# A change to a kernel

A Trainium2 kernel in raw Bass. Each change is traced through the code before it is run; then its result is given, and at the end why.

## The inputs

From the reference program:

~~~python
kernel_name = 'mk_gnn_ffn_d1_gnn_r8_7a94a8'
_drawn_inputs = setup_inputs
def setup_inputs(seed: int=0):
    np.random.seed(seed)
    _w = jnp.asarray
    def _rec_inputs():
        import jax
        import jax.numpy as jnp
        _gk = jax.random.key(seed)
        x = -0.0003713 + 1 * jax.random.normal(jax.random.fold_in(_gk, 1), (6250, 256), jnp.float32)
        src = jax.random.randint(jax.random.fold_in(_gk, 2), (100000,), 0, 6250, jnp.int32)
        dst = jnp.minimum((6250 * jax.random.uniform(jax.random.fold_in(_gk, 3), (100000,)) ** 2.0).astype(jnp.int32), 49999)
        _o = jnp.argsort(dst, stable=True)
        src = src[_o]
        dst = dst[_o]
        return (x, src, dst)
    x, src, dst = _rec_inputs()
    def _L0_gnn_setup():
        import jax, jax.numpy as jnp
        import numpy as np
        N, E, D_IN, D_OUT = (6250, 200000, 256, 256)
        key = jax.random.key(seed)
        k1, k2, k3, k4, k5, k6 = jax.random.split(key, 6)
        x = jax.random.normal(k1, (N, D_IN), dtype=jnp.float32)
        edge_index = jax.random.randint(k2, (2, E), 0, N, dtype=jnp.int64)
        s = 1.0 / np.sqrt(D_IN)
        W1 = jax.random.uniform(k3, (D_OUT, D_IN), minval=-s, maxval=s, dtype=jnp.float32)
        b1 = jax.random.uniform(k4, (D_OUT,), minval=-s, maxval=s, dtype=jnp.float32)
        W2 = jax.random.uniform(k5, (D_OUT, D_IN), minval=-s, maxval=s, dtype=jnp.float32)
        b2 = jax.random.uniform(k6, (D_OUT,), minval=-s, maxval=s, dtype=jnp.float32)
        return {'x': x, 'W1': W1, 'b1': b1, 'W2': W2, 'b2': b2, 'edge_index': edge_index}
    _L0_gnn_all = _L0_gnn_setup()
    _L0_gnn_in = {k: v for k, v in _L0_gnn_all.items() if k in ('W1', 'b1', 'W2', 'b2')}
    del _L0_gnn_all
    def _L0_ffn_setup():
        import jax, jax.numpy as jnp
        import numpy as np
        B, S, D, H, E, K = (8, 1024, 256, 1024, 8, 2)
        key = jax.random.key(seed)
        ks = jax.random.split(key, 7)
        s_in = 1.0 / np.sqrt(D)
        s_hid = 1.0 / np.sqrt(H)
        return {'x': jax.random.normal(ks[0], (B, S, D), dtype=jnp.float32), 'Wg': jax.random.uniform(ks[1], (E, D), jnp.float32, -s_in, s_in), 'bg': jax.random.uniform(ks[2], (E,), jnp.float32, -s_in, s_in), 'W1': jax.random.uniform(ks[3], (E, H, D), jnp.float32, -s_in, s_in), 'b1': jax.random.uniform(ks[4], (E, H), jnp.float32, -s_in, s_in), 'W2': jax.random.uniform(ks[5], (E, D, H), jnp.float32, -s_hid, s_hid), 'b2': jax.random.uniform(ks[6], (E, D), jnp.float32, -s_hid, s_hid)}
    _L0_ffn_all = _L0_ffn_setup()
    _L0_ffn_in = {k: v for k, v in _L0_ffn_all.items() if k in ('Wg', 'bg', 'W1', 'b1', 'W2', 'b2')}
    del _L0_ffn_all
    return {'x': x, 'src': src, 'dst': dst, 'L0_gnn_W1': _L0_gnn_in['W1'], 'L0_gnn_b1': _L0_gnn_in['b1'], 'L0_gnn_W2': _L0_gnn_in['W2'], 'L0_gnn_b2': _L0_gnn_in['b2'], 'L0_ffn_Wg': _L0_ffn_in['Wg'], 'L0_ffn_bg': _L0_ffn_in['bg'], 'L0_ffn_W1': _L0_ffn_in['W1'], 'L0_ffn_b1': _L0_ffn_in['b1'], 'L0_ffn_W2': _L0_ffn_in['W2'], 'L0_ffn_b2': _L0_ffn_in['b2']}
def setup_inputs(seed=0):
    import zlib
    import numpy as np
    out = dict(_drawn_inputs(seed))
    spreads = {}
    factors = {'L0_ffn_b1': 6.405, 'L0_ffn_b2': 5.036}
    for name, (base, spread) in spreads.items():
        noise = np.random.default_rng([zlib.crc32(name.encode()), seed]).standard_normal(out[name].shape)
        drawn = base * np.exp(spread * noise) if base else spread * noise
        out[name] = jnp.asarray(drawn.astype(out[name].dtype))
    for name, factor in factors.items():
        out[name] = (out[name] * factor).astype(out[name].dtype)
    return out
~~~

## The kernel

This version passes the check below. Parts that the changes do not touch are left out, as marked.

~~~python
from contextlib import ExitStack
import concourse.bass as bass
from concourse import mybir
ALU = mybir.AluOpType
ACT = mybir.ActivationFunctionType
AX = mybir.AxisListType
F32 = mybir.dt.float32
F16 = mybir.dt.float16
I32 = mybir.dt.int32
ENG = mybir.EngineType
P = 128
N = 6250
# ... lines 13 to 18 left out
EDGES = 100000
# ... lines 20 to 26 left out
EP = 125
EC = EDGES // EP
COLS = [128, 176, 240, 256]
NG = len(COLS)
COL0 = [sum(COLS[:g]) for g in range(NG + 1)]
HALVES = 2
UNIT = HALVES * P
UNITS = [-(-EP * c // UNIT) for c in COLS]
UNIT0 = [sum(UNITS[:g]) for g in range(NG + 1)]
CH = [HALVES * u for u in UNITS]
SEGS = [-(-(u + NT - 1) // 8) * 8 for u in UNITS]
SEG0 = [sum(SEGS[:g]) for g in range(NG + 1)]
RUN = SEGS[0:NG - 1] + [UNITS[NG - 1] + NT - 1]
ALL = SEG0[NG - 1] + RUN[NG - 1]
CHMAX, UMAX, SMAX = max(CH), max(UNITS), max(SEGS)
COUNTS = 1023
assert SEG0[NG] <= COUNTS
RU = 8
BACK = 4
WIDE = 16
BW = NT + 1
TH = WIDE // 2 * BW
RT = [c // WIDE for c in COLS]
RT0 = [sum(RT[:g]) for g in range(NG + 1)]
# ... lines 51 to 57 stand in the diff
QUAD = 4
SEG_BANKS = (0, 1, 2, 3, 6, 7)
# ... lines 60 to 66 stand in the diff
def parts_of(span):
    a, b = 8 * span // 100, 42 * span // 100
    return (0, a), a + LAG + 1, (a + LAG + 2, b), b + LAG + 1, (b + LAG + 2, span - FAR + LAG)
COUNT, START, RANK, WHERE, PLACE = zip(*(parts_of(n - 16) for n in SEGS[0:NG - 1]))
TABLE = [(r[1] + 6, r[1] + 10, r[1] + 14, n - 15, n - 11, n - 7) for r, n in zip(RANK, SEGS)]
SELF = (4, 118)
PAIRS = -(-NT // 2)
STEPS = 2 * PAIRS + 4
def blocks_of(p):
    return range(2 * p, min(2 * p + 2, NT))
def added_in(t):
    return 2 * (t // 2) + 5
FIRST = UNITS[NG - 1] - 3
DRAIN = FIRST + NT + 18
TINY = 1e-30
assert SELF[1] + 4 <= FIRST
UE = U * E
CHUNK = [0, 14, 35, 42, 49]
NCH = len(CHUNK) - 1
LATE = 35
TC = 7
RX = 3
NA = 10
RING3 = SEG0[NG - 1] + FIRST
# ... lines 91 to 123 left out
def share(window, total, k):
    a, b = window
    if not a <= k < b:
        return range(0)
    return range(total * (k - a) // (b - a), total * (k - a + 1) // (b - a))
def gnn_moe(nc, x, xt, src, dst, gw1t, gw2t, gb1, gb2, wgt, bg, w1, b1, w2, b2, out):
# ... lines 130 to 134 left out
    with ExitStack() as ctx:
        def sb(name, shape, dt=F32):
            return ctx.enter_context(nc.sbuf_tensor(name, shape, dt))
        def sem(name):
            return ctx.enter_context(nc.semaphore(name))
# ... lines 140 to 144 left out
        before = sb("before", [P, P])
# ... lines 146 to 182 left out
        val1 = take(EC)
        blk2 = take16(2 * EC).rearrange("p (c r) -> p c r", r=2)
        val1_2 = take16(2 * COLS[0]).rearrange("p (c r) -> p c r", r=2)
        val2_2 = take16(2 * EC).rearrange("p (c r) -> p c r", r=2)
# ... lines 187 to 204 left out
        src_i, dst_i, tmp_i = (arena[:, shared + k * EC:shared + (k + 1) * EC].bitcast(I32) for k in range(3))
        assert shared + 3 * EC <= room[0]
# ... lines 207 to 263 left out
        prob_a = take(COLS_A).rearrange("p (k t) -> p k t", k=K)
        consumed, base_a, limit = take(E), take(E), take(E)
        taken = both_of[:, 0:FB * E].rearrange("p (t e) -> p t e", e=E)
        tok_ai = [gotx[0][:, i * COLS_A:(i + 1) * COLS_A].bitcast(I32) for i in range(3)]
        ge_a = gotx[1].bitcast(F16)[:, 0:NA * E].rearrange("p (j e) -> p j e", e=E)
        ge_an = gotx[1][:, NA * E // 2:NA * E // 2 + NA]
        pidx, oidx = take(SC, I32), take(SC, I32)
        gidx = take(SC, I32)
        texp = take(TILES, I32)
        gstage, sstage, pstage = (take(2 * TT, I32).rearrange("p (b n) -> p b n", b=2) for _ in range(3))
        weight = take(2 * TT).rearrange("p (b n) -> p b n", b=2)
        prob_rows = take(P)
        assert room[0] <= free_to, (room[0], free_to)
        w1b = agg[:, 0:2 * DK * H].rearrange("p (b k h) -> p b k h", b=2, k=DK)
        a = 2 * DK * H
        w2b = agg[:, a:a + 2 * HB * D].rearrange("p (b k d) -> p b k d", b=2, k=HB)
        a += 2 * HB * D
        b2b = agg[:, a:a + 2 * D].rearrange("p (b d) -> p b d", b=2)
        a += 2 * D
        b1b = agg[:, a:a + 2 * HB].rearrange("p (b k) -> p b k", b=2)
        a += 2 * HB
        xg = agg[:, a:a + 2 * TT * D].rearrange("p (b n d) -> p b n d", b=2, n=TT)
        FREED = -(-a // W)
        FREED_X = -(-(a + 2 * TT * D) // W)
# ... lines 288 to 293 stand in the diff
        s_mm, s_y = (sem(n) for n in ("linear_done", "y_copied"))
        s_xt = [sem(f"xt_in{i}") for i in range(NB)]
        s_yst = [sem(f"y_stored{b}") for b in range(3)]
        s_ones = sem("row_ones")
        s_v = sem("vector_steps")
        s_oho, s_ohf, s_s0 = (sem(n) for n in (
            "block_onehots", "block_onehots_used", "starts_ready"))
        s_ta, s_tb, s_ma, s_mb, s_c3, s_where = (sem(n) for n in (
            "ranks_a", "ranks_b", "picked_a", "picked_b", "starts_kept", "positions_ready"))
        s_q, s_c, s_vd, s_va, s_pt, s_ple = (sem(n) for n in (
            "onehots_q", "onehots_c", "scaled_by_vector", "scaled_by_scalar", "tile_placed", "group_placed"))
        s_ge, s_e1, s_unit, s_e3, s_low, s_rowtab, s_lane, s_e6, s_laneT, s_e8, s_tab = (sem(n) for n in (
            "steps_ready", "segment_blocks", "segment_units", "segment_bounds", "bounds_kept", "rows_listed",
            "lanes_listed", "lanes_turned", "lanesT_kept", "lanes_picked", "tables_ready"))
        s_row = [sem(f"rows_in{r}") for r in range(RU)]
        s_units, s_free, s_oh16, s_oh, s_agg, s_sum = (sem(n) for n in ("units_in", "units_free", "onehot16_ready", "onehot_ready", "segment_multiplied", "segment_summed"))
        s_w1s, s_w1c, s_mm1, s_add1, s_bias = (sem(n) for n in (
            "w1_summed", "w1_centred", "self_done", "self_added", "bias_added"))
        s_xT1 = [sem(f"xt_pair_in{b}") for b in range(2)]
        s_h, s_nm2, s_sq2, s_std2, s_xn2, s_tr2, s_xT2 = (sem(n) for n in ("h_ready", "less_mean2", "squared2", "std2", "normed2", "transposed2", "xT2_ready"))
        s_rs2 = sem("scales2")
        s_gate, s_gadd, s_texp = sem("gates_done"), sem("gates_read"), sem("tile_experts")
        s_xst = [sem(f"xtab_stored{u}") for u in range(U)]
        s_xa = [sem(f"xtab_a_stored{u}") for u in range(U)]
        s_dif, s_exp = sem("difference"), sem("exp_done")
        s_tot, s_sums, s_qx, s_cx, s_qv, s_cv, s_px, s_pl = (sem(n) for n in (
            "totals_e", "totals_summed", "onehots_qx", "onehots_cx", "onehots_qv", "onehots_cv", "tile_placed_x", "placed_e"))
        s_gidx, s_route, s_kept = sem("gather_routed"), sem("routed"), sem("first_totals_kept")
        s_pass = sem("passed")
        s_gst, s_sst = sem("gather_staged"), sem("scatter_staged")
        s_g2, s_sc2 = [sem(f"tokens_in{b}") for b in (0, 1)], [sem(f"tokens_out{b}") for b in (0, 1)]
        s_w1, s_w2 = [sem(f"w1_in{b}") for b in (0, 1)], [sem(f"w2_in{b}") for b in (0, 1)]
        s_ft, s_fx, s_fh, s_fr, s_fy, s_fo = (sem(n) for n in (
            "ffn_transposed", "ffn_xT", "ffn_hidden", "ffn_relu", "ffn_out", "ffn_biased"))
        s_prob, s_pT, s_prow, s_ptab = (sem(n) for n in ("weights_ready", "weights_turned", "weight_rows", "weights_stored"))
        s_pst, s_pg, s_fb = sem("weights_staged"), [sem(f"weights_in{b}") for b in (0, 1)], sem("ffn_unweighted")
        s_out = sem("h_stored")
        xt_cols = xt.rearrange("(k p) n -> p k n", p=P)
        x_v = x[0:(NT - 1) * P, :].rearrange("(t p) d -> p t d", p=P)
# ... lines 333 to 338 stand in the diff
            return (j * TC, 0, NA) if j < TA else ((j - TA) * TC, NA, SC)
        def hidden_bank(j, m):
            return bank[1 + (j * HB + m) % 3] if isinstance(j, int) and j < NA else bank[1 + m % 4]
        def out_bank(j, b):
            return bank[7] if isinstance(j, int) and j < NA else bank[5 + b]
        def loaded(eng, table, a, n, top_value):
            _, at = nc.values_load_multi_w_load_instructions(
                table[0:1, a:a + n], engines=[eng], min_val=0, max_val=top_value,
                skip_runtime_bounds_check_because="the table's own making bounds it")
            return at
        block = ctx.enter_context(nc.Block())
        @block.sync
        def _(sp):
            sp.dma_start(src_i[0:EP, :], src.rearrange("(p c) -> p c", p=EP)).then_inc(s_src, 16)
            sp.dma_start(dst_i[0:EP, :], dst.rearrange("(p c) -> p c", p=EP)).then_inc(s_dst, 16)
            def store_y(j):
                n = min(4, NT - 4 * j)
                sp.wait_ge(s_y, 4 * j + n)
                b = j % 3
                sp.dma_start(y_v[:, 4 * j:4 * j + n, :], ybuf[:, 4 * b:4 * b + n, :]).then_inc(s_yst[b], 16)
            for i in range(NB):
                full = U if i < NB - 1 else U - 1
                sp.dma_start(node[:, i * U:i * U + full, :], x_v[:, i * U:i * U + full, :]).then_inc(s_x[i], 16)
                if i == 0:
# ... lines 363 to 373 left out
            sp.dma_start(gb[:, 0], gb1.rearrange("(a n) -> a n", a=1).to_broadcast([P, D])).then_inc(s_w, 16)
            sp.dma_start(gb[:, 1], gb2.rearrange("(a n) -> a n", a=1).to_broadcast([P, D])).then_inc(s_w, 16)
            store_y(4)
            sp.dma_start(gate_w[:, :, :], wgt.rearrange("p (k e) -> p k e", e=E)).then_inc(s_w, 16)
            sp.dma_start(gate_b[:, :], bg.rearrange("(a n) -> a n", a=1).to_broadcast([P, E])).then_inc(s_w, 16)
# ... lines 379 to 383 left out
            def free(v):
                g = max(g for g in G if UNIT0[g] <= v)
                k = v - UNIT0[g]
                if k % 16 == 0:
                    sp.wait_ge(s_tab, g + 1)
                    sp.sem_inc(s_pass)
                    done[:] = [n_segs & COUNTS for n_segs in loaded(ENG.SP, until[g % 2], k, min(16, UNITS[g] - k), 2 * SEG0[NG])]
                sp.wait_ge(s_agg, done[k % 16] if k < UNITS[g] - 1 else SEG0[g] + RUN[g])
                sp.sem_inc(s_free)
            done = []
            for v in range(UNIT0[NG]):
                sp.wait_ge(s_row[v % RU], 16 * HALVES * (v // RU + 1))
                sp.sem_inc(s_units)
# ... lines 397 to 404 left out
            def weights(j, b, first):
                e = sp.value_load(texp[0:1, bass.ds(j, 1)], min_val=0, max_val=E - 1)
                new = 1
                if not first:
# ... lines 409 to 411 left out
                    sp.sem_inc(s_pass)
# ... lines 413 to 415 left out
                if not first:
                    sp.wait_ge(s_fo, j - 1)
                    sp.sem_inc(s_pass)
                sp.dma_start(w2b[:, b].rearrange("p k d -> p (k d)"),
                             w2[bass.ds(e, 1)].rearrange("e p n -> (e p) n"), cond=new).then_inc(s_w2[b], 16)
                sp.dma_start(b2b[:, b], b2[bass.ds(e, 1), :].to_broadcast([P, D]), cond=new).then_inc(s_w2[b], 16)
# ... lines 422 to 435 left out
            sp.sem_inc(s_pass)
# ... lines 437 to 444 left out
        def _(pool):
# ... lines 446 to 449 left out
            pool.memset(xT[:, NB - 1, :, N - (NB - 1) * U * P:U * P], 0.0).then_inc(s_tail0, 1)
            pool.memset(ones[:, :], 1.0).then_inc(s_const, 1)
            pool.memset(ones16[:, :], 1.0).then_inc(s_const, 1)
            pool.memset(eps[:, :], EPS).then_inc(s_const, 1)
            pool.memset(zeros[:, :], 0.0).then_inc(s_const, 1)
            pool.memset(s0[:, 0:2], 0.0).then_inc(s_const, 1)
            pool.memset(prod0[:, 0:2], 0.0).then_inc(s_const, 1)
            count_up(iota[:, :], [[1, P + 1]])
            count_up(iota_c[:, :], [[1, 512]])
            count_up(lanes16[:, :], [[1, P]], 1)
            count_up(part[:, 0:1], [[1, 1]], 0, 1)
            count_up(part[:, 1:2], [[1, 1]], P, 1)
            count_up(part[:, 2:3], [[1, 1]], 1, 1)
            pool.wait_ge(s_const, 12)
            def triangle(tile, of, op, a, down_lanes):
                pool.affine_select(out=tile, in_=of, compare_op=op, fill=0.0, base=0,
                                   pattern=[[a, P]], channel_multiplier=down_lanes).then_inc(s_const, 1)
            triangle(ident[:, :], ones[:, :], ALU.is_equal, -1, 1)
            triangle(tri16[:, :], ones16[:, :], ALU.is_gt, 1, -1)
            triangle(rem16[:, :], ones16[:, :], ALU.is_ge, -1, 1)
            triangle(before[:, :], ones[:, :], ALU.is_gt, 1, -1)
            count_up(down[:, :], [[-1, E]], E)
            def means(i):
# ... lines 473 to 478 stand in the diff
                pool.memset(agg3[:, at, 0:D], 0.0).then_inc(s_clear, 1)
# ... lines 480 to 485 stand in the diff
                pool.wait_ge(s_yst[b], 16 * (5 if b == 0 else 4))
            pool.memset(rows[:, :, :, D:W], 1.0).then_inc(s_ones, 1)
            for g in G:
                pool.wait_ge(s_rowtab, g + 1)
                for k in range(UNITS[g]):
                    v = UNIT0[g] + k
                    if v >= RU:
                        pool.wait_ge(s_free, v - RU + 1)
                    for h in range(HALVES):
                        c = HALVES * k + h
                        pool.indirect_dma_start(out=rows[:, v % RU, h, 0:D], out_offset=None, in_=ytab[:, :],
                                                in_offset=bass.IndirectOffsetOnAxis(ap=rowidx[g % 2][:, c:c + 1], axis=0)).then_inc(s_row[v % RU], 16)
            for u in range(U):
                pool.wait_ge(s_xa[u], 16 * (FB // U))
            pool.wait_ge(s_h, FREED_X)
            def fetch(j, b, wait):
                pool.wait_ge(s_gst, j + 1)
                if wait:
                    pool.wait_ge(s_ft, j - 1)
                pool.sem_inc(s_pass)
                table = xtab_a if isinstance(j, int) and j < NA else xtab
                for n in range(TT):
                    pool.indirect_dma_start(out=xg[:, b, n, :], out_offset=None, in_=table[:, :],
                                            in_offset=bass.IndirectOffsetOnAxis(ap=gstage[:, b, n:n + 1], axis=0)).then_inc(s_g2[b], 16)
            def fetch_weights(j, b):
                table = ptab_a if isinstance(j, int) and j < NA else ptab
                pool.wait_ge(s_pst, j + 1)
                pool.sem_inc(s_pass)
# ... lines 514 to 516 left out
            def deliver(j, b, landed):
# ... lines 518 to 521 left out
                pool.sem_inc(s_pass)
# ... lines 523 to 560 left out
        def _(act):
# ... lines 562 to 566 left out
            def squares(t):
                if t >= BY_DVE * U:
                    act.wait_ge(s_lma, t + 1 - BY_DVE * U)
# ... lines 570 to 572 left out
            def roots(i):
                act.wait_ge(s_sqx, (i + 1) * U)
                at = slice(i * U, (i + 1) * U)
# ... lines 576 to 583 left out
            def spread(t):
                if BY_DVE * U <= t + 2 < NT:
# ... lines 586 to 589 left out
            def scaled_column(g, c):
                j, u = PT0[g] + c // PC, c % PC
                if u == 0:
# ... lines 593 to 595 left out
                    act.sem_inc(s_pass)
                at = slice(COL0[g] + c, COL0[g] + c + 1)
                act.activation(val[j % PB][0:EP, u, 0, :], ohq[j % PB][0:EP, u, :], ACT.Copy, scale=val1[0:EP, at]).then_inc(s_va, 1)
            for t in range(AHEAD):
                spread(t)
            for t in range(NT + 1):
# ... lines 602 to 605 left out
                for c in share(FIRST_PLACED, COLS[0], t + 1):
# ... lines 607 to 613 left out
            def turned_in(p):
                if p >= 2:
                    act.wait_ge(s_mm1, p - 1)
                first = 2 * p * P
                n = min(2 * P, N - first)
                act.dma_start(turned2[:, p % 2, :, 0:n], xt_cols[:, :, first:first + n]).then_inc(s_xT1[p % 2], 16)
# ... lines 620 to 627 left out
            def roots_h(i):
                act.wait_ge(s_sq2, (i + 1) * U)
                at = slice(i * U, (i + 1) * U)
# ... lines 631 to 703 left out
            for g in G:
                for k in range(RUN[g]):
# ... lines 706 to 708 left out
                    if g < 3:
                        for c in share(PLACE[g], COLS[g + 1], k):
                            scaled_column(g + 1, c)
                    else:
                        for t in share(SELF, STEPS, k - LAG):
# ... lines 714 to 730 left out
            for j in range(NA):
# ... lines 732 to 756 left out
                for m in share(TAKEN, TX, j):
# ... lines 758 to 772 left out
        def _(pe):
            pe.wait_ge(s_const, 15)
            def count_tile(s, t):
                j = OH0[s] + t
                pe.wait_ge(s_oho, j + 1)
                tile = oh[j % OHB]
                pe.matmul(rank_a[0:1, 0:TH], ones16[0:EP, 0:1], tile[0:EP, 0:TH], start=(t == 0), stop=(t == RT[s] - 1), skip_group_check=True)
                mm = pe.matmul(rank_b[0:1, 0:TH], ones16[0:EP, 0:1], tile[0:EP, TH:2 * TH], start=(t == 0), stop=(t == RT[s] - 1), skip_group_check=True)
                mm.then_inc(s_ohf, 1)
            def rank_part(s, t):
                last = t == RT[s]
                if t == 0:
# ... lines 785 to 787 left out
                    pe.matmul(rank_a[0:EP, 0:TH], ones[0:1, 0:EP], s0[0:1, 2:2 + TH], start=True, stop=False, skip_group_check=True)
                    pe.matmul(rank_b[0:EP, 0:TH], ones[0:1, 0:EP], s0[0:1, 2 + TH:2 + 2 * TH], start=True, stop=False, skip_group_check=True)
                j = OH0[s] + RT[s] + t
                if not last:
                    pe.wait_ge(s_oho, j + 1)
                for half, (b, s_done, s_got) in enumerate(((rank_a, s_ta, s_ma), (rank_b, s_tb, s_mb))):
                    at = slice(half * TH, (half + 1) * TH)
                    if t > 0:
                        pe.wait_ge(s_got, RT0[s] + t)
                        mm = pe.matmul(b[0:EP, 0:TH], rem16[0:EP, 0:EP], oh[(j - 1) % OHB][0:EP, at], start=False, stop=last, skip_group_check=True)
                        if half == 1:
                            mm.then_inc(s_ohf, 1)
                    if not last:
                        pe.matmul(b[0:EP, 0:TH], tri16[0:EP, 0:EP], oh[j % OHB][0:EP, at], start=False, stop=False, skip_group_check=True).then_inc(s_done, 1)
            def place_ends(start, g):
                mm = pe.matmul(placed[:, :], zeros[0:EP, 0:P], iota_c[0:EP, :], start=start, stop=not start, skip_group_check=True)
                if not start:
                    mm.then_inc(s_ple, 1)
            def place(g, c):
# ... lines 807 to 816 left out
                for v in range(2):
                    mm = pe.matmul(placed[:, v * 256:v * 256 + CH[g]], val[j % PB][0:EP, u, v, :], ohc[j % PB][0:EP, u, 0:CH[g]],
# ... lines 819 to 823 left out
            def segment_blocks(s):
                pe.wait_ge(s_ge, s + 1)
                if s > 0:
                    pe.wait_ge(s_tab, s)
                pe.matmul(misc[:, 0:SEGS[s]], ones[0:NT, :], ge_seg[0:NT, 0:SEGS[s]], start=True, stop=True, skip_group_check=True)
                pe.matmul(misc[:, SMAX:SMAX + UNITS[s]], ones[0:NT, :], ge_unit[0:NT, 0:UNITS[s]], start=True, stop=True, skip_group_check=True).then_inc(s_e1, 1)
            def segment_bounds(s):
                pe.wait_ge(s_unit, s + 1)
                pe.matmul(misc[:, 0:SEGS[s]], step_b[0:NT, :], ge_seg[0:NT, 0:SEGS[s]], start=True, stop=True, skip_group_check=True)
                pe.matmul(misc[:, SMAX:SMAX + SEGS[s]], own_b[0:NT, :], ge_seg[0:NT, 0:SEGS[s]], start=True, stop=True, skip_group_check=True).then_inc(s_e3, 1)
            def lanes_turned(s):
                pe.wait_ge(s_lane, s + 1)
                pe.wait_ge(s_low, s + 1)
                for h in range(HALVES):
                    mm = pe.transpose(misc[0:UNITS[s], h * P:(h + 1) * P], lane1.rearrange("p (u h) -> p u h", h=HALVES)[:, 0:UNITS[s], h], ident[:, :])
                mm.then_inc(s_e6, 1)
            def lanes_picked(s):
                pe.wait_ge(s_laneT, s + 1)
                for h in range(HALVES):
                    mm = pe.matmul(misc[:, h * SMAX:h * SMAX + SEGS[s]], laneT[0:UNITS[s], h, :], picked[0:UNITS[s], 0:SEGS[s]], start=True, stop=True, skip_group_check=True)
                mm.then_inc(s_e8, 1)
            def y_part(t):
                i, u = divmod(t, U)
                if t == 0:
                    pe.wait_ge(s_w2c, 1)
                if u == 0:
                    pe.wait_ge(s_xt[i], 16)
                if t >= 4:
                    pe.wait_ge(s_y, t - 3)
                for k in range(DK):
# ... lines 854 to 869 stand in the diff
                if t == 36:
                    segment_bounds(0)
                for c in share(FIRST_PLACED, COLS[0], t):
                    place(0, c)
            lanes_turned(0)
            lanes_picked(0)
            pe.wait_ge(s_ones, 1)
            pe.wait_ge(s_y, NT)
            def self_part(t):
                if t % 2 == 0 and t >= 4:
                    p = t // 2 - 2
                    if p == 0:
                        pe.wait_ge(s_w1c, 2)
                    pe.wait_ge(s_xT1[p % 2], 16 * (p // 2 + 1))
                    if p >= 2:
                        pe.wait_ge(s_add1, 2 * (p - 1))
                    for u, n in enumerate(blocks_of(p)):
                        for k in range(DK):
                            mm = pe.matmul(bank[4 + p % 2][:, u * D:(u + 1) * D], turned2[:, p % 2, k, u * P:(u + 1) * P], gw[:, 0, k, :],
                                           start=(k == 0), stop=(k == DK - 1))
                    mm.then_inc(s_mm1, 1)
            def weight_sums():
                pe.wait_ge(s_w, 16 * 7)
                for k in range(DK):
                    pe.matmul(bank[5][:, 0:D], ones[:, :], gw[:, 0, k, :], start=(k == 0), stop=(k == DK - 1))
                for k in range(DK):
                    mm = pe.matmul(bank[5][:, D:D + E], ones[:, :], gate_w[:, k, :], start=(k == 0), stop=(k == DK - 1))
# ... lines 897 to 951 left out
            def beside(g, k):
                if g < 3:
                    s = g + 1
                    for t in share(COUNT[g], RT[s], k):
                        count_tile(s, t)
                    for t in share(RANK[g], RT[s] + 1, k):
                        rank_part(s, t)
                    if k == TABLE[g][0]:
                        segment_blocks(s)
# ... lines 961 to 966 left out
                else:
                    if k == 0:
                        weight_sums()
                    for t in share(SELF, STEPS, k):
                        self_part(t)
                    tail(k - FIRST)
            def placed_beside(g, k):
                if g < 3:
                    for c in share(PLACE[g], COLS[g + 1], k):
                        place(g + 1, c)
            for g in G:
                for k in range(RUN[g]):
                    n = SEG0[g] + k
                    if k == 0:
                        pe.wait_ge(s_tab, g + 1)
                        pe.sem_inc(s_pass)
# ... lines 983 to 1008 left out
            def turn(j, b, half, first):
                pe.wait_ge(s_g2[b], (half + 1) * 16 * TT)
                if not first:
# ... lines 1012 to 1028 left out
            def output(j, b, half, first):
                pe.wait_ge(s_w2[b], (half + 1) * 32)
                if first:
# ... lines 1032 to 1046 left out
            for j in range(NA):
# ... lines 1048 to 1061 left out
                for m in share(TAKEN, TX, j):
# ... lines 1063 to 1076 left out
        def _(v):
            n_v = Count()
            def step(ins):
                ins.then_inc(s_v, 1)
                v.wait_ge(s_v, n_v.up())
            def begun(ins):
                ins.then_inc(s_v, 1)
                n_v.up()
            def settle():
                v.wait_ge(s_v, n_v.value())
            def pairs(a, u, n):
                return a.rearrange("p (u a) r -> p u a r", a=1).to_broadcast([EP, u, n // 2, 2])
            def counted(u, n):
                return iota_c[0:EP, 0:n].rearrange("p (u a r) -> p u a r", u=1, r=2).to_broadcast([EP, u, n // 2, 2])
            def in_pairs(a):
                return a.rearrange("p u (a r) -> p u a r", r=2)
            def block_onehots(s, t, again):
                j = OH0[s] + (RT[s] if again else 0) + t
                c = COL0[s] + t * WIDE
                if j >= OHB:
                    v.wait_ge(s_ohf, j - OHB + 1)
                v.tensor_tensor(in_pairs(oh[j % OHB][0:EP, :].rearrange("p (u b) -> p u b", b=BW)), counted(WIDE, BW),
                                pairs(blk2[0:EP, c:c + WIDE, :], WIDE, BW), ALU.is_equal).then_inc(s_oho, 1)
            def starts(s):
                v.wait_ge(s_ohf, OH0[s] + RT[s])
                settle()
                for half, b in enumerate((rank_a, rank_b)):
                    begun(v.tensor_copy(prod[0:1, :].rearrange("p (b u) -> p u b", u=WIDE)[:, half * 8:half * 8 + 8, :],
                                        b[0:1, 0:TH].rearrange("p (u b) -> p u b", b=BW)))
                settle()
                step(v.tensor_tensor_scan(excl[0:1, :], prod0[0:1, 1:1 + 2 * TH], zeros[0:1, 0:1].to_broadcast([1, 2 * TH]), 0.0, ALU.add, ALU.add))
                step(v.tensor_copy(s0[0:1, 2:2 + 2 * TH].rearrange("p (u b) -> p b u", b=BW), excl[0:1, :].rearrange("p (b u) -> p b u", u=WIDE)))
                v.sem_inc(s_s0)
                block_onehots(s, 0, True)
            def rank_slot(s, t):
                if t > 0:
                    picked_ranks(s, t - 1)
                if t + 1 < RT[s]:
                    block_onehots(s, t + 1, True)
            def picked_ranks(s, t):
                j = OH0[s] + RT[s] + t
                k = RT0[s] + t + 1
                settle()
# ... lines 1120 to 1122 left out
                v.tensor_tensor(prod[0:EP, 0:TH], rank_a[0:EP, 0:TH], oh[j % OHB][0:EP, 0:TH], ALU.mult).then_inc(s_ma, 1)
                v.wait_ge(s_tb, k)
                v.tensor_tensor(prod[0:EP, TH:2 * TH], rank_b[0:EP, 0:TH], oh[j % OHB][0:EP, TH:2 * TH], ALU.mult).then_inc(s_mb, 1)
                v.wait_ge(s_ma, k)
                v.wait_ge(s_mb, k)
                v.tensor_reduce(pos[0:EP, t * WIDE:(t + 1) * WIDE], prod[0:EP, :].rearrange("p (u b) -> p u b", b=BW), AX.X, ALU.add).then_inc(s_v, 1)
                n_v.up()
            def positions(s):
                C = COLS[s]
                settle()
                v.wait_ge(s_q, PT0[s])
                v.wait_ge(s_c, PT0[s])
                pi, pt = pos_i[0:EP, 0:C], pos_t[0:EP, 0:C]
                def doubled(k):
                    return v.tensor_copy(pos_cq[0:EP, k, 0:C, :], pt.rearrange("p (c r) -> p c r", r=1).to_broadcast([EP, C, 2]))
                step(v.tensor_copy(pi, pos[0:EP, 0:C]))
                step(v.tensor_scalar(pt, pi, 7, None, ALU.logical_shift_right))
                step(doubled(0))
                step(v.tensor_scalar(pt, pi, P - 1, None, ALU.bitwise_and))
                step(doubled(1))
            def place_tile(s, i):
# ... lines 1144 to 1148 left out
                v.tensor_tensor(in_pairs(ohq[j % PB][0:EP]), counted(PC, P), pairs(pos_cq[0:EP, 1, c:c + PC, :], PC, P), ALU.is_equal).then_inc(s_q, 1)
                v.tensor_tensor(in_pairs(ohc[j % PB][0:EP, :, 0:CH[s]]), counted(PC, CH[s]), pairs(pos_cq[0:EP, 0, c:c + PC, :], PC, CH[s]),
                                ALU.is_equal).then_inc(s_c, 1)
                v.wait_ge(s_q, j + 1)
                if s == 0:
                    m = PC - BY_ACT
                    v.tensor_tensor(in_pairs(val[j % PB][0:EP, BY_ACT:PC, 0, :]), in_pairs(ohq[j % PB][0:EP, BY_ACT:PC]),
                                    pairs(val1_2[0:EP, c + BY_ACT:c + PC, :], m, P), ALU.mult)
                c += COL0[s]
                v.tensor_tensor(in_pairs(val[j % PB][0:EP, :, 1, :]), in_pairs(ohq[j % PB][0:EP]), pairs(val2_2[0:EP, c:c + PC, :], PC, P), ALU.mult).then_inc(s_vd, 1)
            def segment_steps(s):
# ... lines 1160 to 1166 left out
                step(v.tensor_scalar(floor_i[0:NT, 1:2], floor_i[0:NT, 0:1], 8, None, ALU.logical_shift_right))
# ... lines 1168 to 1171 left out
                v.sem_inc(s_ge)
            def segment_units(s):
# ... lines 1174 to 1181 left out
                v.sem_inc(s_unit)
# ... lines 1183 to 1185 left out
                step(v.tensor_scalar(slot_t[0:1, 0:n], unit_i[0:1, 0:n], RU - 1, None, ALU.bitwise_and))
                begun(v.tensor_scalar(slot[b][0:1, 0:n], slot_t[0:1, 0:n], HALVES * W, None, ALU.mult))
            def segment_bounds(s):
# ... lines 1189 to 1192 left out
                v.sem_inc(s_low)
            def rows_listed(s):
# ... lines 1195 to 1197 left out
                settle()
# ... lines 1199 to 1201 left out
                begun(v.tensor_scalar(w[2], w[1], 7, None, ALU.logical_shift_right))
                step(v.tensor_scalar(w[3], w[1], P - 1, None, ALU.bitwise_and))
                begun(v.tensor_scalar(lane1[:, 0:m], w[3], 1.0, None, ALU.add))
                step(v.scalar_tensor_tensor(out=w[1], in0=w[0], scalar=8.0, in1=w[2], op0=ALU.mult, op1=ALU.add))
                v.sem_inc(s_lane)
                step(v.tensor_scalar(rowidx[s % 2][:, 0:m], w[1], 0.0, None, ALU.max))
                v.sem_inc(s_rowtab)
            def lanes_kept(s):
                v.wait_ge(s_e6, s + 1)
                v.tensor_copy(laneT[0:UNITS[s]].rearrange("p h q -> p (h q)"), misc[0:UNITS[s], 0:HALVES * P]).then_inc(s_laneT, 1)
            def lanes_of(s):
                n = SEGS[s]
                v.wait_ge(s_e8, s + 1)
                at = [lane_of[:, 0:n, h] for h in range(HALVES)]
                def doubled(a):
                    return a.rearrange("p (k r) -> p k r", r=1).to_broadcast([P, n, 2])
                for h in range(HALVES):
                    begun(v.scalar_tensor_tensor(out=at[h], in0=low[:, 0:n], scalar=part[:, h:h + 1], in1=misc[:, h * SMAX:h * SMAX + n],
                                                 op0=ALU.is_le, op1=ALU.mult))
                settle()
                for h in range(HALVES):
                    begun(v.scalar_tensor_tensor(out=lane2[s % 2][:, 0:n, h, :], in0=doubled(high[:, 0:n]), scalar=part[:, h:h + 1],
                                                 in1=doubled(at[h]), op0=ALU.is_gt, op1=ALU.mult))
                settle()
                v.sem_inc(s_tab)
            def sums(i):
                v.wait_ge(s_x[i], 16 if i < NB - 1 else 32)
                at = slice(i * U, (i + 1) * U)
                v.tensor_reduce(total[:, at], node[:, at, :], AX.X, ALU.add).then_inc(s_sumx, 1)
            def reciprocals(i):
# ... lines 1232 to 1271 stand in the diff
            reciprocals(5)
            for i in range(PT[0]):
                place_tile(0, i)
                if i == 1:
                    segment_units(0)
                if i == 6:
                    reciprocals(6)
                if i == 5:
                    segment_bounds(0)
            rows_listed(0)
            lanes_kept(0)
            lanes_of(0)
            v.wait_ge(s_w, 16 * 7)
            begun(v.tensor_tensor(gb[:, 0], gb[:, 0], gb[:, 1], ALU.add))
            def lane_onehots(q):
                g = max(g for g in G if SEG0[g] <= q * QUAD)
                k = q * QUAD - SEG0[g]
                if q >= 2:
                    v.wait_ge(s_oh, q - 1)
                m = QUAD * HALVES
                v.tensor_tensor(onehot16[q % 2].rearrange("p k (m r) -> p k m r", r=2),
                                lanes16[:, :].rearrange("p (a m r) -> p a m r", a=1, r=2).to_broadcast([P, m, P // 2, 2]),
                                lane2[g % 2][:, k:k + QUAD].rearrange("p k h (a r) -> p (k h) a r", a=1).to_broadcast([P, m, P // 2, 2]),
                                ALU.is_equal).then_inc(s_oh16, 1)
            def centred_weights():
                v.wait_ge(s_w1s, 1)
                v.scalar_tensor_tensor(out=gw[:, 0], in0=bank[5][:, 0:D].rearrange("p (a n) -> p a n", a=1).to_broadcast([P, DK, D]),
                                       scalar=-1.0 / D, in1=gw[:, 0], op0=ALU.mult, op1=ALU.add).then_inc(s_w1c, 1)
                v.scalar_tensor_tensor(out=gate_w[:, :, :], in0=bank[5][:, D:D + E].rearrange("p (a n) -> p a n", a=1).to_broadcast([P, DK, E]),
                                       scalar=-1.0 / D, in1=gate_w[:, :, :], op0=ALU.mult, op1=ALU.add).then_inc(s_w1c, 1)
            def self_steps(t):
                if t % 2 == 1 and t >= 5:
                    p = (t - 5) // 2
# ... lines 1305 to 1308 left out
            def biased(i):
                v.wait_ge(s_add1, (i + 1) * U)
                a = node[:, i * U:(i + 1) * U, :]
                v.tensor_tensor(a, a, gb[:, 0:1, :].to_broadcast([P, U, D]), ALU.add).then_inc(s_bias, 1)
            def routing_constants():
                for a, b in zip(CHUNK, CHUNK[1:]):
                    begun(v.tensor_scalar(fresh_of[:, a * E:b * E].rearrange("p (e n) -> p e n", e=E),
                                          iota[:, 0:b - a].rearrange("p (a n) -> p a n", a=1).to_broadcast([P, E, b - a]), 1.0, None, ALU.min))
                begun(v.tensor_scalar(col2, iota[:, 0:COLS_E].rearrange("p (c r) -> p c r", r=1).to_broadcast([P, COLS_E, 2]), float(P), None, ALU.mult))
# ... lines 1318 to 1327 left out
            def spread_out(i):
                at = slice(i * U, (i + 1) * U)
# ... lines 1330 to 1332 left out
            def each_expert(a, n):
                return a.rearrange("p (n a) -> p n a", a=1).to_broadcast([P, n, E])
            def each_node(a, n):
                return a.rearrange("p (a e) -> p a e", a=1).to_broadcast([P, n, E])
            def scores(i):
                at = slice(i * U, (i + 1) * U)
# ... lines 1339 to 1343 left out
            def chunk(c):
                return slice(CHUNK[c], CHUNK[c + 1]), CHUNK[c + 1] - CHUNK[c]
# ... lines 1346 to 1361 left out
            def counted_tokens(c):
                at, n = chunk(c)
                if c == NCH - 1:
                    for k in range(K):
                        begun(v.tensor_scalar(sel[k][:, NT - 1], sel[k][:, NT - 1], late, None, ALU.mult))
                    settle()
# ... lines 1368 to 1370 left out
                v.sem_inc(s_tot)
            def scanned(c):
                at = slice(CHUNK[c] * E, CHUNK[c + 1] * E)
# ... lines 1374 to 1387 left out
            def two_of(a, n):
                return a.rearrange("p (c r) -> p c r", r=1).to_broadcast([P, n, 2])
            def token_tile(j):
# ... lines 1391 to 1395 left out
                def spread(a, m):
                    return a[:, c:c + TC, :].rearrange("p u (a r) -> p u a r", a=1).to_broadcast([P, TC, m // 2, 2])
                def steps(a, b):
                    return iota_c[:, a:b].rearrange("p (u a r) -> p u a r", u=1, r=2).to_broadcast([P, TC, (b - a) // 2, 2])
# ... lines 1400 to 1403 left out
            def tile_experts(a, b, ge, ge_n):
                step(v.tensor_tensor(ge[0:1, 0:b - a], iota[0:1, a:b].rearrange("p (j a) -> p j a", a=1).to_broadcast([1, b - a, E]),
                                     tiles_to[0:1, :].rearrange("p (a e) -> p a e", a=1).to_broadcast([1, b - a, E]), ALU.is_ge))
                step(v.tensor_reduce(ge_n[0:1, 0:b - a], ge[0:1, 0:b - a], AX.X, ALU.add))
                v.tensor_scalar(texp[0:1, a:b], ge_n[0:1, 0:b - a], -1.0, None, ALU.add).then_inc(s_texp, 1)
            def listed(found, a, b, nodes):
# ... lines 1410 to 1412 left out
                v.sem_inc(s_gidx)
                begun(v.tensor_scalar(pidx[:, a:b], found, 1.0, -1.0, ALU.max, ALU.add))
                step(v.scalar_tensor_tensor(out=oidx[:, a:b], in0=gidx[:, a:b], scalar=-1.0, in1=gotx[1][:, 0:b - a], op0=ALU.add, op1=ALU.add))
                v.sem_inc(s_route)
            def first_tiles(n):
                at = slice(0, FB)
                if n == 0:
                    v.tensor_tensor(top[:, 1, at], top[:, 1, at], top[:, 0, at], ALU.subtract).then_inc(s_dif, 1)
                if n == 2:
# ... lines 1422 to 1428 left out
                    v.sem_inc(s_kept)
                if n == 3:
                    step(v.tensor_scalar(tiles_i[1], tiles_i[0], 7, None, ALU.logical_shift_right))
# ... lines 1432 to 1451 left out
                if n == 9:
                    step(v.tensor_scalar(tok_ai[0].rearrange("p (k t) -> p k t", k=K), tokpos[:, :, at], -1.0, None, ALU.add))
                    begun(v.tensor_scalar(tok_ai[1], tok_ai[0], 7, None, ALU.logical_shift_right))
                    step(v.tensor_scalar(tok_ai[2], tok_ai[0], P - 1, None, ALU.bitwise_and))
# ... lines 1456 to 1465 left out
            def tail(r):
                settle()
# ... lines 1468 to 1475 left out
                if 0 <= r - 3 < NT:
                    settle()
                    h_row(r - 3)
                first_tiles(r - RANKED)
            def tile_of(window, s, k):
                return [c // PC for c in share(window, COLS[s], k) if c % PC == 0]
            def beside(g, k):
                if g < 3:
                    s = g + 1
                    for t in share(COUNT[g], RT[s], k):
                        block_onehots(s, t, False)
                    if k == START[g]:
                        starts(s)
                    for t in share(RANK[g], RT[s] + 1, k):
# ... lines 1490 to 1497 left out
                else:
# ... lines 1499 to 1502 left out
                    for t in share(SELF, STEPS, k):
# ... lines 1504 to 1523 left out
            def totals_read():
# ... lines 1525 to 1527 left out
                step(v.tensor_scalar(tiles_i[1], tiles_i[0], 7, None, ALU.logical_shift_right))
# ... lines 1529 to 1537 left out
                settle()
                step(v.tensor_tensor(score[:, 0:FB], score[:, 0:FB], taken, ALU.add))
            def slots_found():
                begun(v.tensor_tensor(top[:, 1, FB:NT], top[:, 1, FB:NT], top[:, 0, FB:NT], ALU.subtract))
                settle()
                v.sem_inc(s_dif)
# ... lines 1544 to 1549 left out
                begun(v.tensor_scalar(tok_i[1], tok_i[0], 7, None, ALU.logical_shift_right))
                step(v.tensor_scalar(tok_i[2], tok_i[0], P - 1, None, ALU.bitwise_and))
                begun(v.tensor_copy(tok_c2, two_of(tok_i[1], COLS_E)))
                step(v.tensor_copy(tok_q2, two_of(tok_i[2], COLS_E)))
            def probabilities():
                at = slice(FB, NT)
# ... lines 1556 to 1559 left out
                v.sem_inc(s_prob)
            def copy_xT(j, b, first):
                v.wait_ge(s_ft, j + 1)
                if not first:
                    v.wait_ge(s_fh, (j - 1) * HB)
                v.tensor_copy(xgT[:, b].rearrange("p k n -> p (k n)"), bank[0][:, 0:DK * T]).then_inc(s_fx, 1)
            def copy_out(j, b, half, first):
                v.wait_ge(s_fy, j + 1)
                v.wait_ge(s_w2[b], (half + 1) * 32)
                if not first:
                    v.wait_ge(s_sc2[b], half * 16 * TT)
                v.tensor_tensor(ysb[:, b], out_bank(j, b)[:, 0:TT * D].rearrange("p (n d) -> p n d", d=D),
                                b2b[:, b:b + 1, :].to_broadcast([P, TT, D]), ALU.add).then_inc(s_fb, 1)
# ... lines 1573 to 1576 left out
            settle()
# ... lines 1578 to 1588 left out
            settle()
            copy_out(1, 1, 0, True)
            for j in range(2, NA):
                if j == 2:
                    totals_read()
                for m in share(TAKEN, TX, j):
# ... lines 1595 to 1637 left out
~~~

## The check

Each version is built for the chip and then run in the instruction-level simulator with its race detector on. The run must end, and the outputs must be finite and agree with the reference within bounds. A version can fail by a data race, a semaphore race, a deadlock, NaN or inf, wrong values, a read of memory that it has not written, or a refusal by the build. The simulator fills memory that was never written with NaN and refuses most reads of bytes that still belong to an earlier tile.

## Change 1, to the kernel above

~~~diff
--- before.py
+++ after.py
@@ -51,7 +51,7 @@
 OH0 = [2 * a for a in RT0]
 PC = 8
 BY_ACT = 4
-FIRST_PLACED = (33, 50)
+FIRST_PLACED = (30, 50)
 PT = [c // PC for c in COLS]
 PT0 = [sum(PT[:g]) for g in range(NG + 1)]
 OHB = 3
@@ -60,7 +60,7 @@
 NPS = len(SEG_BANKS)
 YB = 12
 AHEAD = 10
-BY_DVE = 4
+BY_DVE = 3
 LAG = 2
 FAR = 4
 PB = 3
@@ -288,6 +288,7 @@
         G = range(NG)
         s_const, s_tail0, s_clear, s_src, s_dst, s_w, s_w2t = (sem(n) for n in (
             "consts", "tail_zeroed", "sums_cleared", "src_in", "dst_in", "weights_in", "w2t_in"))
+        s_dig, s_ev = sem("edge_digits"), sem("edge_values")
         s_x = [sem(f"x_in{i}") for i in range(NB)]
         s_sumx, s_lm, s_lma, s_sqx, s_std, s_rstd = (sem(n) for n in ("summed", "less_mean", "less_mean_by_act", "squared", "std", "rstd"))
         s_w2s, s_w2c = sem("w2_summed"), sem("w2_centred")
@@ -333,6 +334,8 @@
         y_v = ytab.rearrange("(t p) d -> p t d", p=P)
         xt_v = xtab[1:NP + 1, :].rearrange("(t p) d -> t p d", p=P)
         xa_v = xtab_a[1:FB * P + 1, :].rearrange("(t p) d -> t p d", p=P)
+        def twice(a, at):
+            return a[:, at].rearrange("p (c r) -> p c r", r=1).to_broadcast([EP, at.stop - at.start, 2])
         def row_of(t):
             return node[:, t, :]
         def tile_x(j):
@@ -473,6 +476,11 @@
                 at = slice(i * U, (i + 1) * U)
                 pool.wait_ge(s_sumx, i + 1)
                 pool.tensor_scalar(less_mean[:, at], total[:, at], -1.0 / D, None, ALU.mult).then_inc(s_lm, 1)
+            def edge_values():
+                pool.wait_ge(s_dig, 1)
+                pool.tensor_tensor(val2_2[0:EP], twice(tmp_i[0:EP, :], slice(0, EC)), twice(src_i[0:EP, :], slice(0, EC)), ALU.add).then_inc(s_ev, 1)
+                pool.wait_ge(s_dig, 2)
+                pool.tensor_scalar(val1[0:EP, :], dst_i[0:EP, :], 1.0, None, ALU.add).then_inc(s_ev, 1)
             def cleared(i):
                 at = slice(i * U, (i + 1) * U)
                 pool.wait_ge(s_mm, min((i + 1) * U + 1, NT))
@@ -480,6 +488,8 @@
                 pool.memset(agg3[:, at, D:W], TINY).then_inc(s_clear, 1)
             for i in range(BY_DVE):
                 means(i)
+                if i == 1:
+                    edge_values()
             for i in range(NB):
                 cleared(i)
             for b in range(3):
@@ -854,16 +864,16 @@
                     mm = pe.matmul(bank[t % 4][:, 0:D], xT[:, i, k, u * P:(u + 1) * P], gw[:, 1, k, :],
                                    start=(k == 0), stop=(k == DK - 1))
                 mm.then_inc(s_mm, 1)
+            for t in range(RT[0]):
+                count_tile(0, t)
             pe.wait_ge(s_w2t, 16)
             for k in range(DK):
                 mm = pe.matmul(bank[3][:, 0:D], ones[:, :], gw[:, 1, k, :], start=(k == 0), stop=(k == DK - 1))
             mm.then_inc(s_w2s, 1)
-            for t in range(RT[0]):
-                count_tile(0, t)
             for t in range(NT + 1):
                 if t < NT:
                     y_part(t)
-                for r in share((8, 32), RT[0] + 1, t):
+                for r in share((3, 27), RT[0] + 1, t):
                     rank_part(0, r)
                 if t == 33:
                     segment_blocks(0)
@@ -1232,40 +1242,36 @@
                 v.wait_ge(s_std, i + 1)
                 v.reciprocal(rstd[:, i * U:(i + 1) * U], std[:, i * U:(i + 1) * U]).then_inc(s_rstd, 1)
             s_, d_, t_ = src_i[0:EP, :], dst_i[0:EP, :], tmp_i[0:EP, :]
-            def twice(a, at):
-                return a[:, at].rearrange("p (c r) -> p c r", r=1).to_broadcast([EP, at.stop - at.start, 2])
             first, rest = slice(0, COLS[0]), slice(COLS[0], EC)
             v.wait_ge(s_src, 16)
             v.wait_ge(s_const, 15)
             step(v.tensor_scalar(t_, s_, 7, None, ALU.logical_shift_right))
             step(v.tensor_copy(blk2[0:EP, first, :], twice(t_, first)))
-            for t in range(3):
+            for t in range(RT[0]):
                 block_onehots(0, t, False)
             sums(0)
+            starts(0)
             v.wait_ge(s_w2s, 1)
             v.scalar_tensor_tensor(out=gw[:, 1], in0=bank[3][:, 0:D].rearrange("p (a n) -> p a n", a=1).to_broadcast([P, DK, D]),
                                    scalar=-1.0 / D, in1=gw[:, 1], op0=ALU.mult, op1=ALU.add).then_inc(s_w2c, 1)
-            for t in range(3, RT[0]):
-                block_onehots(0, t, False)
             sums(1)
-            starts(0)
             reciprocals(0)
-            sums(2)
             step(v.tensor_copy(blk2[0:EP, rest, :], twice(t_, rest)))
-            step(v.tensor_scalar(t_, s_, P - 1, None, ALU.bitwise_and))
+            begun(v.tensor_scalar(t_, s_, P - 1, None, ALU.bitwise_and))
             v.wait_ge(s_dst, 16)
+            settle()
             step(v.tensor_scalar(s_, d_, 7, 7, ALU.bitwise_and, ALU.logical_shift_left))
-            step(v.tensor_tensor(val2_2[0:EP], twice(t_, slice(0, EC)), twice(s_, slice(0, EC)), ALU.add))
-            sums(3)
-            reciprocals(1)
+            v.sem_inc(s_dig)
+            step(v.tensor_scalar(d_, d_, 3, None, ALU.logical_shift_right))
+            v.sem_inc(s_dig)
             for t in range(RT[0] + 1):
                 rank_slot(0, t)
-                if t == 0:
-                    step(v.tensor_scalar(t_, d_, 3, None, ALU.logical_shift_right))
-                    step(v.tensor_scalar(val1[0:EP, :], t_, 1.0, None, ALU.add))
-                    begun(v.tensor_copy(val1_2[0:EP], twice(val1[0:EP, :], first)))
-                if t in (2, 4, 7):
-                    reciprocals(2 + (2, 4, 7).index(t))
+                if t == 1:
+                    sums(2)
+                if t in (1, 3, 5, 7):
+                    reciprocals(1 + (1, 3, 5, 7).index(t))
+            v.wait_ge(s_ev, 2)
+            begun(v.tensor_copy(val1_2[0:EP], twice(val1[0:EP, :], first)))
             positions(0)
             segment_steps(0)
             settle()
~~~

### Trace

1. The hunks, in order.
 - `FIRST_PLACED` goes from (33, 50) to (30, 50). It drives `place` on PE and `scaled_column(0, c)` on ACT.
 - `BY_DVE` goes from 4 to 3. It touches `sums`, `means`, `squares`, `spread`, `s_sumx`, `s_lm` and `s_lma`.
 - New semaphores `s_dig` and `s_ev`.
 - `twice` moves outward so that Pool can use it.
 - Pool gains `edge_values`. It reads `tmp_i`, `src_i` and `dst_i`, and writes `val2_2` and `val1`, after `means(1)`.
 - PE does all `count_tile(0, t)` before the W2 sums in bank[3], and the rank window becomes (3, 27).
 - DVE is reordered: all eight first one-hots, `starts(0)` early, the digits split off with `s_dig`, new places for `sums` and `reciprocals`, and a wait on `s_ev`.

2. PE and DVE prologue. RT[0] = 128/16 = 8 and OHB = 3. DVE `block_onehots(0, 3, False)` waits `s_ohf` >= 1, and the last (j = 7) waits >= 5. Can PE supply them? `count_tile` now stands before `pe.wait_ge(s_w2t, 16)` and needs only `s_oho`, so `s_ohf` reaches 8. `starts(0)` waits for 8, and its `block_onehots(0, 0, True)` has j = 8 and waits 6. DVE then waits `s_w2s`, which PE issues next without needing DVE. No cycle here.

3. Edge values on Pool. `t_` (low 7 bits of src) is issued with `begun`, then `settle()`, then `step` on `s_`, then `v.sem_inc(s_dig)`. Both inputs have completed by that increment. The next DVE write is `d_`, in place, which the first Pool instruction does not read. `s_dig` reaches 2 after that `step`, and Pool then reads `d_`.
   Values: `val2_2` is at most 127 + 7·128 = 1023, exact in fp16. `val1` is dst >> 3, plus 1, as before. The operands are SBUF, which Pool may read.
   DVE reads `val1` after `v.wait_ge(s_ev, 2)`, and `place_tile` reads `val2_2` later still. That orders both. Each Pool instruction increments `s_ev` by one, so 2 requires both.

4. Do `means` suffice for three blocks? Pool runs `means(0)`, `means(1)`, `edge_values`, `means(2)`. `sums(2)` runs on DVE in rank slot 1, after both `s_dig` increments, so Pool is never stuck behind it. ACT covers rows from 21 with `BY_DVE * U <= t + 2 < NT`. The bodies of `squares` and `spread` are partly left out.

5. Rank window (3, 27), total 9, span 24. r = 0 falls at t = 5 (9·3//24 = 1), r = 1 at t = 8, r = 2 at 10, r = 3 at 13, r = 4 at 16, r = 5 at 18, r = 6 at 21, r = 7 at 24, r = 8 at 26. Could DVE starve PE of `rstd`? `y_part(t)` waits `s_y` >= t - 3, so block 1 is needed from t = 11, block 2 from 18, block 3 from 25, block 4 from 32. DVE does `reciprocals(1)` in slot 1 (needs r = 0, at t = 5), `reciprocals(2)` in slot 3 (r = 2, t = 10), `reciprocals(3)` in slot 5 (r = 4, t = 16) and `reciprocals(4)` in slot 7 (r = 6, t = 21). Each comes before its need, so the rank phase drains.

6. The new placement window on PE: `share((30, 50), 128, t)`.
   - t = 30: 0..5.
   - t = 31: 6..11.
   - t = 32: range(128·2//20, 128·3//20) = 12..18.
   - t = 33: 19..24.

   With PC = 8, column 16 is the first column of tile 2, and it is met at t = 32.
   Who makes tile 2? DVE runs `place_tile(0, 0)`, `place_tile(0, 1)`, then `if i == 1: segment_units(0)`, and only then `place_tile(0, 2)`. What does `segment_units(0)` need? It consumes the sums of steps that PE's `segment_blocks` leaves in `misc`, signalled by `s_e1`. The wait itself is in left-out lines, but `s_e1` has no other evident purpose. PE issues `segment_blocks(0)` under `if t == 33`, after the whole of trip 32.

7. Follow that to its end. PE at t = 32 in `place(0, 16)` needs `val` and `ohc` of tile 2. DVE is in `segment_units(0)` needing `s_e1` >= 1. PE's instruction that raises it lies behind the blocked one on an in-order queue. Neither moves.
   With the old window (33, 50), placing began at t = 33 and `segment_blocks(0)` preceded it in the same trip, so there was no cycle. Three trips earlier breaks that.

8. ACT, with the same window at `t + 1`. At ACT trip t = 29 the share is columns 0..5, so `scaled_column(0, 0)` needs tile 0's `ohq`. DVE makes tile 0 only after `reciprocals(5)`, which waits `s_std` >= 6. `roots(5)` waits `s_sqx` >= 42, so it needs `squares(41)`. AHEAD = 10 spreads are done before the loop, so row 41 would be reached at trip 31 if the loop body (left out) calls `spread(t + AHEAD)`. Trip 29 would then block before trip 31.
   The old window reached this at trip 32, one past 31, which fits that reading. This is a second cycle, met earlier, though it rests on the unseen call.

9. `reciprocals(6)` after `place_tile(0, 6)`: under the same reading `roots(6)` is at ACT trip 38. At trip 37 the share for k = 38 is 51..56, and column 56 opens tile 7, made after `reciprocals(6)`. Another cycle of the same form. Under the old window, k = 39 reached only column 51, in tile 6.

10. `segment_bounds(0)` at PE t = 36 against DVE i = 5: columns through t = 35 end at 128·6//20 - 1 = 37, which is tile 4. This one closes, because tile 4 precedes i = 5.

11. Weighing. The Pool handoff is ordered by `s_dig` and `s_ev`, and the rank window drains. The earlier placement window makes PE and ACT demand tiles whose producer on DVE waits for later work of those same engines. These cycles do not depend on timing. The forecast is a hang around trip 29 of ACT or trip 32 of PE, before any output is produced. The remaining doubt is the left-out wait lines.

Verdict before the run: it deadlocks (chance of passing: 6 in 100).

### Result

The version was refused by the build.

~~~text
AssertionError: tensor_tensor on nc.gpsimd: add with in0 dt.int32, in1 dt.int32 and out dt.float16 has no Pool-engine datapath: with a floating-point out the Pool engine runs only pow, or add, subtract and mult on floating-point inputs (neuron-cc: NCC_IBIR766 "the Pool engine only supports pow/add/subtract/mult for float TensorTensor", or NCC_IXCG966 / NCC_IXCG083 when in0 is a 32- or 64-bit integer); use nc.vector.tensor_tensor
  line 1641, in kernel: gnn_moe(nc, *args, o)
  line 447, in gnn_moe: @block.gpsimd
  line 492, in _: edge_values()
  line 481, in edge_values: pool.tensor_tensor(val2_2[0:EP], twice(tmp_i[0:EP, :], slice(0, EC)), twice(src_i[0:EP, :], slice(0, EC)), ALU.add).then_inc(s_ev, 1)
~~~

## Trying a fix

The message refuses the first instruction of `edge_values`: `pool.tensor_tensor` adds `tmp_i` and `src_i`, both dt.int32, into `val2_2`, dt.float16. As the message puts it, with a floating-point output Pool's `tensor_tensor` adds only floating-point inputs, and `twice` changes the shape, not the dtype. The change set this off by moving the add from `v` to `pool`. A repair needs an engine that converts integers; the Vector engine ran this same add before. The add goes back there, after `s_dig` has released Pool, so `val1` still comes from Pool. One `s_dig` and one `s_ev` increment then remain. No other printed Pool instruction has this two-integer form. The refusal also hid the cycle of step 6: PE meets column 16 at t = 32, while `segment_blocks(0)` comes at t = 33. The `FIRST_PLACED` line alone brings it, so it returns to (33, 50).

~~~diff
--- before.py
+++ after.py
@@ -52,5 +52,5 @@
 PC = 8
 BY_ACT = 4
-FIRST_PLACED = (30, 50)
+FIRST_PLACED = (33, 50)
 PT = [c // PC for c in COLS]
 PT0 = [sum(PT[:g]) for g in range(NG + 1)]
@@ -479,6 +479,4 @@
             def edge_values():
                 pool.wait_ge(s_dig, 1)
-                pool.tensor_tensor(val2_2[0:EP], twice(tmp_i[0:EP, :], slice(0, EC)), twice(src_i[0:EP, :], slice(0, EC)), ALU.add).then_inc(s_ev, 1)
-                pool.wait_ge(s_dig, 2)
                 pool.tensor_scalar(val1[0:EP, :], dst_i[0:EP, :], 1.0, None, ALU.add).then_inc(s_ev, 1)
             def cleared(i):
@@ -1262,7 +1260,7 @@
             settle()
             step(v.tensor_scalar(s_, d_, 7, 7, ALU.bitwise_and, ALU.logical_shift_left))
-            v.sem_inc(s_dig)
             step(v.tensor_scalar(d_, d_, 3, None, ALU.logical_shift_right))
             v.sem_inc(s_dig)
+            step(v.tensor_tensor(val2_2[0:EP], twice(t_, slice(0, EC)), twice(s_, slice(0, EC)), ALU.add))
             for t in range(RT[0] + 1):
                 rank_slot(0, t)
@@ -1271,5 +1269,5 @@
                 if t in (1, 3, 5, 7):
                     reciprocals(1 + (1, 3, 5, 7).index(t))
-            v.wait_ge(s_ev, 2)
+            v.wait_ge(s_ev, 1)
             begun(v.tensor_copy(val1_2[0:EP], twice(val1[0:EP, :], first)))
             positions(0)
~~~

The refused form is gone, and both counts are one on each side. With (33, 50), `segment_blocks(0)` again precedes all placing on PE. Two risks stay: the build may refuse the int32 input of Pool's `tensor_scalar`, and `dst_i`, which shares the arena with left-out tiles, is now read by Pool during the rank slots, so a tile written there could race. The rank window drains by recount. Passing is more likely than not. Chance of passing: 62 in 100.

The patched version passed the check.

The run confirms that the build takes `val1` on Pool from an int32 input, and that the check finds no race there; the patched version was not run on a chip. The patch cures the fault. It gives up Pool's share of `val2_2`, and the placement start at 30. No run tested `FIRST_PLACED` alone, and the wait of `segment_units(0)` on `s_e1` stands in left-out lines. So the try stated too firmly that the refusal hid step 6's cycle and that the `FIRST_PLACED` line alone brings it; that is likely from the printed lines, but unproven. An earlier trip in `if t == 33:`, the guard of `segment_blocks(0)`, might break that cycle too, but not those of steps 8 and 9. The try also put it too strongly that a repair needs an engine that converts integers: Pool's `tensor_scalar` built with an int32 input, and the message is about `tensor_tensor`, which Pool could still run on floating-point inputs. The forecast's remark on left-out tiles in the arena was a guess.

## Why change 1 failed

The deciding rule comes from the build's message: on Pool, an elementwise add of two tensors that writes floating point must also read floating point. What protected these lines before the change was the choice of engine, `v.tensor_tensor`. The refusal comes when `edge_values()` is traced, before any wait or count matters.

On a chip. The build refuses this version, so no program exists and nothing reaches a chip.

The trace in hindsight. Step 3 went wrong. It closed legality with "The operands are SBUF, which Pool may read", which tests the memory and leaves out the dtypes. It even noted that the result is exact in fp16. `.bitcast(I32)` on the inputs beside `take16` on the output shows a mixed integer-to-float add newly placed on Pool. The Trainium skill's GPSIMD page describes exact integer add only with inputs and output all one 32-bit integer dtype, a cue that this mix needed a check.

The cycles of steps 6 to 9 were not run, since the build stopped first. The arithmetic of step 6 holds: column 16 falls at t = 32, before `if t == 33`. The patched version restores the old window and so avoids them, but its pass does not show that the earlier window hangs. Steps 6 and 7 rest on a left-out wait in `segment_units(0)`, and steps 8 and 9 on a left-out call. Step 11 should still have ranked a build refusal ahead of any hang.

To carry over. When an elementwise instruction moves from `nc.vector` to `nc.gpsimd`, check the operation together with the dtype of each input and of the output, besides the memory they lie in. A `tensor_tensor` add of integer inputs into a floating-point output is refused on Pool; this does not carry over to `tensor_scalar`, whose add on the int32 `dst_i` was built.
